# A change to a kernel

A Trainium2 kernel in raw Bass for eight cores. Each change is traced through the code before it is run; then its result is given, and at the end why.

## The inputs

From the reference program:

~~~python
kernel_name = 'mk_prb_d1_jaxref_2048_597602'
def setup_inputs(seed: int = 0):
    np.random.seed(seed)
    _w = jnp.asarray
    def _L0_attn_setup():
        import jax, jax.numpy as jnp
        import numpy as np
        HIDDEN = 2048
        NUM_HEADS = 16
        HEAD_DIM = HIDDEN // NUM_HEADS
        RANK = 64
        BATCH = 1
        SEQ = 2048
        key = jax.random.key(seed)
        k1, k2, k3, k4, k5 = jax.random.split(key, 5)
        s_in = 0.02
        return {'hidden_states': jax.random.normal(k1, (BATCH, SEQ, HIDDEN), jnp.float32), 'Wq': jax.random.normal(k2, (RANK, HIDDEN), jnp.float32) * s_in, 'Wk': jax.random.normal(k3, (RANK, HIDDEN), jnp.float32) * s_in, 'Wv': jax.random.normal(k4, (HIDDEN, HIDDEN), jnp.float32) * s_in, 'Wo': jax.random.normal(k5, (HIDDEN, HIDDEN), jnp.float32) * s_in}
    _L0_attn_in = _L0_attn_setup()
    def _L0_ffn_setup():
        import jax, jax.numpy as jnp
        import numpy as np
        B, S, D, H = (4, 2048, 2048, 8192)
        def fwht(x):
            orig_shape = x.shape
            n = orig_shape[-1]
            x = x.reshape(-1, n)
            h = 1
            while h < n:
                xb = x.reshape(-1, n // (2 * h), 2, h)
                a = xb[:, :, 0, :]
                b = xb[:, :, 1, :]
                x = jnp.stack([a + b, a - b], axis=2).reshape(-1, n)
                h *= 2
            scale = jnp.asarray(1.0 / np.sqrt(n), dtype=x.dtype)
            return (x * scale).reshape(orig_shape)
        key = jax.random.key(seed)
        kx, k1, k2, k3 = jax.random.split(key, 4)
        x = jax.random.normal(kx, (B, S, D), dtype=jnp.float32)
        W1 = jax.random.normal(k1, (H, D), dtype=jnp.float32) * (1.0 / np.sqrt(D))
        W2 = jax.random.normal(k2, (D, H), dtype=jnp.float32) * (1.0 / np.sqrt(H))
        W3 = jax.random.normal(k3, (H, D), dtype=jnp.float32) * (1.0 / np.sqrt(D))
        return {'x': x, 'W1': W1, 'W2': W2, 'W3': W3}
    _L0_ffn_in = _L0_ffn_setup()
    _d = {
        "L0_attn_hidden_states": _L0_attn_in["hidden_states"],
        "L0_attn_Wq": _L0_attn_in["Wq"],
        "L0_attn_Wk": _L0_attn_in["Wk"],
        "L0_attn_Wv": _L0_attn_in["Wv"],
        "L0_attn_Wo": _L0_attn_in["Wo"],
        "L0_ffn_W1": _L0_ffn_in["W1"],
        "L0_ffn_W2": _L0_ffn_in["W2"],
        "L0_ffn_W3": _L0_ffn_in["W3"],
    }
    _x0 = _d["L0_attn_hidden_states"]
    _d["L0_attn_hidden_states"] = jax.random.normal(jax.random.fold_in(jax.random.key(seed), 1), (8, 2048, 2048), dtype=_x0.dtype)
    del _x0
    return _d
~~~

## The kernel

This version passes the check below. Parts that the changes do not touch are left out, as marked.

~~~python
import contextlib
import numpy as np
import ml_dtypes
import concourse.bass as bass
import concourse.mybir as mybir
from concourse.bass_utils import run_bass_kernel_spmd
F32 = mybir.dt.float32
BF16 = mybir.dt.bfloat16
AXX = mybir.AxisListType.X
AF = mybir.ActivationFunctionType
ALU = mybir.AluOpType
BF = ml_dtypes.bfloat16
EPS = 1e-5
KB = 1024
T, D, H, R = 2048, 2048, 8192, 64
DT, TT, HT = D // 128, T // 128, H // 128
NP = HT // 2
NU = 4 * NP
XO = [j + 8 * e for j in range(8) for e in range(2)]
POS = (2, 3, 1, 5, 4, 6, 7)
BANK = (0, 1, 2, 3, 0, 1, 3)
XBLK = {2: 0, 3: 1, 4: 2, 5: 3, 1: 4, 6: 5, 7: 6}
WRAW = {3: 0, 4: 3}
WSUM = {1: 0, 2: 1, 5: 2, 6: 3, 7: 4}
ABLK = {1: 5, 2: 4, 3: 0, 4: 1, 5: 6, 6: 2, 7: 3}
ATTBLK = {1: 5, 2: 4, 3: 0, 4: 3, 5: 6, 6: 2, 7: 1}
BBLK = {1: 2, 2: 0, 3: 5, 4: 6, 5: 1, 6: 4, 7: 3}
DPOS = (3, 5, 2, 4, 1, 6, 7)
DADD = {3: ((1, 1), (3, 1)), 5: ((1, 1), (0, -1)), 2: ((2, 1), (3, -1)), 4: ((2, 1), (0, 1)),
        1: ((0, 1), (3, 1)), 6: ((3, 1),), 7: ((0, -1),)}
DLAST = {5: 1, 4: 2, 6: 3, 7: 0}
DGRP = (4, 0, 1, 2, 3)
NGRP = 2 * 7 * 5
RING = 6
PAIR = (3, 1, 2, 0)
F1_UNITS, F2_UNITS = (2, 61), (64, 124)
def _hadamard(n):
    h = np.array([[1.0]], dtype=np.float64)
    while h.shape[0] < n:
        h = np.block([[h, h], [h, -h]])
    return h
def plan_first_stage():
    place, second, tenants, n = {}, {}, [0] * 4, 0
    def take(key, bufs):
        nonlocal n
        place[key] = (n, bufs[0], tenants[bufs[0]])
        second[key] = tenants[bufs[-1]]
        for b in bufs:
            tenants[b] += 1
        n += 1
    for dt in range(4):
        take(("wvo", 0, dt), [dt])
    rot = 0
    def turn(key):
        nonlocal rot
        take(key, [rot % 4])
        rot += 1
    for dt in range(4, DT):
        turn(("wvo", 0, dt))
        if dt >= 6:
            turn(("xt", dt - 6))
    for i in range(10, TT):
        turn(("xt", i))
        if i >= 11:
            turn(("u", 0, i - 11))
    turn(("qk", 0))
    turn(("qk", 1))
    for i in range(TT):
        take(("sc", i), [0, 1])
        take(("u", 0, i + 5) if i < 11 else ("wvo", 1, i - 7), [2 + i % 2])
    rot = 0
    for dt in range(9, DT):
        turn(("wvo", 1, dt))
    for dt in range(4):
        turn(("wvo", 1, dt))
    for i in range(TT):
        turn(("u", 1, i))
    return place, second, tenants, n
def plan_fold():
    at = [[[] for _ in range(7)] for _ in range(NU)]
    for first, (u0, u1) in ((0, F1_UNITS), (256, F2_UNITS)):
        for i in range(256):
            u, pos = divmod(i * 7 * (u1 - u0) // 256, 7)
            at[u0 + u][pos].append(first + i)
    return at
def build_program():
    nc = bass.Bass("TRN2", target_bir_lowering=False, dynamic_dma_scratch_size=1024)
    x = nc.dram_tensor("x", [T, D], F32, kind="ExternalInput").ap()
    wqk = nc.dram_tensor("wqk", [128, DT * 128], F32, kind="ExternalInput").ap()
    wo = nc.dram_tensor("wo", [2, DT, 128, 1024], F32, kind="ExternalInput").ap()
    wva = nc.dram_tensor("wva", [DT, 128, 512], F32, kind="ExternalInput").ap()
    wvb_ = nc.dram_tensor("wvb_", [DT - 4, 128, DT * 128], F32, kind="ExternalInput").ap()
    w1 = nc.dram_tensor("w1", [NP, 128, 4096], F32, kind="ExternalInput").ap()
    w3 = nc.dram_tensor("w3", [NP, 128, 4096], F32, kind="ExternalInput").ap()
    w2 = nc.dram_tensor("w2", [2 * HT, 128, 1024], F32, kind="ExternalInput").ap()
    h128c = nc.dram_tensor("h128", [128, 128], BF16, kind="ExternalInput").ap()
    h64c = nc.dram_tensor("h64", [128, 64], BF16, kind="ExternalInput").ap()
    idc = nc.dram_tensor("identc", [128, 128], BF16, kind="ExternalInput").ap()
    fconst = nc.dram_tensor("fconst", [128, 2], F32, kind="ExternalInput").ap()
    out = nc.dram_tensor("out", [T, D], F32, kind="ExternalOutput").ap()
    s_t1 = nc.dram_tensor("s_t1", [2 * HT, 2, 64, 2, 512], BF16, kind="Internal").ap()
    s_as = nc.dram_tensor("s_as", [7, 1024, 1024], BF16, kind="Internal").ap()
    s_hs = nc.dram_tensor("s_hs", [7, 2, 128, NP, 512], BF16, kind="Internal").ap()
    s_ws = nc.dram_tensor("s_ws", [7, 128, NP + 8, 1024], BF16, kind="Internal").ap()
    t1_rows = s_t1.rearrange("(h a) c t e x -> a c (t e) h x", h=2)
    as_rows = s_as.rearrange("i p j -> p i j")
    hs_rows = s_hs.rearrange("i s p k t -> s k p i t")
    ws_rows = s_ws.rearrange("i p k d -> k p i d")
    place, second, s1_tenants, s1_tiles = plan_first_stage()
    fold_at = plan_fold()
    stack = contextlib.ExitStack()
    def sem(name):
        return stack.enter_context(nc.semaphore(name))
    const_in, wqk_in = sem("const_in"), sem("wqk_in")
    wo_in = [sem(f"wo_in{i}") for i in range(4)]
    wva_in = [sem(f"wva_in{i}") for i in range(8)]
    wv_in = [sem(f"wv_in{i}") for i in range(2)]
    x_in = [sem(f"x_in{i}") for i in range(3)]
    wo_cast, wva_cast, wv_cast, wva_done = sem("wo_cast"), sem("wva_cast"), sem("wv_cast"), sem("wva_done")
    ln_stats, ln_mean, ln_sd, ln_rstd, ln_bias, ln_norm = (
        sem("ln_stats"), sem("ln_mean"), sem("ln_sd"), sem("ln_rstd"), sem("ln_bias"), sem("ln_norm"))
    s1_full = sem("s1_full")
    s1_free = [sem(f"s1_free{b}") for b in range(4)]
    negm_done, sum_done, recip_done, a_done, as_done = (
        sem("negm_done"), sem("sum_done"), sem("recip_done"), sem("a_done"), sem("as_done"))
    a_out = [sem("a_out0"), sem("a_out1")]
    us_done = sem("us_done")
    u_out = [sem("u_out0"), sem("u_out1")]
    xs_done = sem("xs_done")
    raw_in = [sem(f"raw_in{i}") for i in range(4)]
    wsum = sem("wsum")
    up_full, rcopy, comb, silu_done, hsum = (
        sem("up_full"), sem("rcopy"), sem("comb"), sem("silu_done"), sem("hsum"))
    hid_out = [sem("hid_out0"), sem("hid_out1")]
    w2_in = [sem(f"w2_in{i}") for i in range(8)]
    fold_full, ev1, ev2, fsum = (
        sem("fold_full"), sem("ev1"), sem("ev2"), sem("fsum"))
    t1_out = [sem(f"t1_out{i}") for i in range(4)]
    t1_in = [sem(f"t1_in{i}") for i in range(3)]
    ws_out = [sem("ws_out0"), sem("ws_out1")]
    da_in = [sem(f"da_in{i}") for i in range(RING)]
    db_in = [sem(f"db_in{i}") for i in range(RING)]
    grp_done, pair_full, acc_add = sem("grp_done"), sem("pair_full"), sem("acc_add")
    xr_in = [sem(f"xr_in{i}") for i in range(4)]
    o_out = [sem(f"o_out{i}") for i in range(4)]
    def sbuf(name, w, dt):
        return stack.enter_context(nc.sbuf_tensor(name, [128, w], dt))
    ident = sbuf("ident", 128, BF16)
    cH = sbuf("cH", 128, BF16)
    cH64 = sbuf("cH64", 64, BF16)
    fcb = sbuf("fcb", 2, F32)
    stat6 = sbuf("stat6", 2 * 24, F32)
    mv = sbuf("mv", 4, F32)
    sd = sbuf("sd", 2, F32)
    rstd = sbuf("rstd", 2, F32)
    nbias = sbuf("nbias", 2, F32)
    negm = sbuf("negm", 2, F32)
    asum = sbuf("asum", 4, F32)
    atot = sbuf("atot", 2, F32)
    arcp = sbuf("arcp", 2, F32)
    ps = stack.enter_context(nc.psum_tensor("ps", [128, 4096], F32))
    def at(name, kb, w, dt):
        return nc.alloc_sbuf_tensor_at(name, [128, w], dt, offset=3 * KB + kb * KB)
    xq = at("xq", 0, 7 * 8192, BF16)
    wob = at("wob", 64, DT * 1024, BF16)
    wof = at("wof", 96, 4 * 1024, F32)
    wvf = at("wvf", 112, 2 * 2048, F32)
    wvb = at("wvb", 128, 2 * 2048, BF16)
    wvo = [at("wvo_lo", 136, 8 * 1024, BF16), at("wvo_hi", 200, 8 * 1024, BF16)]
    xbuf = at("xbuf", 152, 3 * D, F32)
    xnbuf = at("xnbuf", 176, 2 * D, BF16)
    wqkb = at("wqkb", 216, DT * 128, BF16)
    qf = at("qf", 152, T, BF16)
    kf = at("kf", 156, T, BF16)
    abuf = at("abuf", 160, 4 * T, BF16)
    asb = at("asb", 176, 3 * 1024, BF16)
    usb = at("usb", 184, 16 * 512, BF16)
    raw = [at(f"raw{i}", kb, 4 * 1024, BF16) for i, kb in enumerate((112, 120, 128, 172))]
    sil = at("sil", 136, 4 * 512, F32)
    lin = at("lin", 144, 2 * 512, F32)
    rbuf = at("rbuf", 148, 2 * 512, F32)
    wset = [at("wset0", 152, 5 * 1024, BF16), at("wset1", 162, 5 * 1024, BF16)]
    hid = at("hid", 180, 16 * 512, BF16)
    w2b = at("w2b", 196, 8 * 1024, BF16)
    t1ev = at("t1ev", 212, 4 * 1024, BF16)
    t1b = at("t1b", 196, 3 * 1024, BF16)
    wsb = at("wsb", 202, 2 * 9 * 512, BF16)
# ... lines 188 to 192 left out
    def cols(t, k, w):
        return t[:, k * w:(k + 1) * w]
    def buf(b):
        return ps[:, b * 1024:(b + 1) * 1024]
    def bank(b):
        return ps[:, b * 512:(b + 1) * 512]
    def blocks(t, w=512):
        return t[:].rearrange("p (s x) -> p s x", x=w)
    def full(key):
        return place[key][0] + 1
    def nslot(total, ring, s):
        return len(range(s, total, ring))
    def wvo_at(dt):
        return wvo[dt // 8][:, (dt % 8) * 1024:(dt % 8 + 1) * 1024]
    def folds(u):
        return [f for of in fold_at[u] for f in of] if 0 <= u < NU else []
# ... lines 209 to 214 left out
    for i in range(TT):
        _, b, before = place["xt", i]
        xt_freed[b] = max(xt_freed.get(b, 0), before + 1)
    def ubank(u, pos):
        return (4 * u + BANK[pos]) % 6
    GATE = {"t": 1, "c12": 2, "w": 3, "c22": 4, "c11": 5}
    LIN = {"t": 1, "c12": 2, "h12": 3, "w": 4, "h21": 5, "c22": 6, "h22": 7, "c11": 8, "h11": 9}
    def step(u, what):
        return (u // 2) * 14 + (5 + LIN[what] if u % 2 else GATE[what])
    def up(u, pos):
        return 7 * u + pos + 1
    def last_unit(p, m):
        return 4 * (p - 1) + 2 + m
    def adds(n, tt):
        k, of = divmod(n, 7)
        whole = sum(len(DADD[i]) for i in DPOS)
        return 4 * (k * whole + sum(len(DADD[i]) for i in DPOS[:of])) + (tt + 1) * len(DADD[DPOS[of]])
    with nc.Block() as block:
        @block.sync
        def _(eng):
            def load_wo(hf, k):
                n = hf * DT + k
                if n >= 4:
                    eng.wait_ge(wo_cast, n - 3)
                eng.dma_start(out=cols(wof, n % 4, 1024), in_=wo[hf, k]).then_inc(wo_in[n % 4], 16)
            def load_wv(n):
                hf, i = divmod(n, 12) if n < 24 else (1, n - 24 + 12)
                if n == 0:
                    eng.wait_ge(wva_cast, 12)
                if n == 1:
                    eng.wait_ge(wva_cast, 16)
                if n >= 2:
                    eng.wait_ge(wv_cast, n - 1)
                src = wvb_[i] if i < 12 else wva[(i - 12) * 4:(i - 11) * 4].rearrange("k p c -> p k c")
                eng.dma_start(out=cols(wvf, n % 2, 2048), in_=src).then_inc(wv_in[n % 2], 16)
            def load_x(i):
                if i >= 3:
                    eng.wait_ge(ln_norm, i - 2)
                t = XO[i]
                eng.dma_start(out=cols(xbuf, i % 3, D), in_=x[t * 128:(t + 1) * 128, :]).then_inc(x_in[i % 3], 16)
# ... lines 255 to 280 left out
            def load_t1(n):
                if n == 0:
                    eng.wait_ge(fold_full, 512)
                    for s in range(4):
                        eng.wait_ge(t1_out[s], 16 * 32)
                if n >= 3:
                    eng.wait_ge(fold_full, 512 + 2 * (n - 3) + 2)
                a, c = (n // 4) + NP * (n % 2), (n // 2) % 2
                eng.dma_start(out=cols(t1b, n % 3, 1024).rearrange("p (h x) -> p h x", h=2),
                              in_=t1_rows[a, c]).then_inc(t1_in[n % 3], 16)
            def store_hid(g):
                p, q = divmod(g, 2)
                eng.wait_ge(hsum, 3 * (g + 1))
                eng.dma_start(out=hs_rows[q, p], in_=blocks(hid)[:, 1 + 7 * q:8 + 7 * q, :]).then_inc(hid_out[q], 16)
            def load_group(n):
# ... lines 296 to 319 left out
                else:
                    for j in range(8):
                        eng.dma_start(out=cols(da[slot], j, 512),
                                      in_=s_as[ATTBLK[m], s * 512:(s + 1) * 512, j * 128:(j + 1) * 128],
                                      transpose=True).then_inc(da_in[slot], 16)
            for u in range(NU):
                if u == NU - 2:
# ... lines 327 to 343 left out
        def _(eng):
            def cast_wo(hf, k):
                n = hf * DT + k
                if hf == 1 and k == 0:
                    eng.wait_ge(s1_full, full(("wvo", 0, DT - 1)))
                eng.wait_ge(wo_in[n % 4], 16 * (n // 4 + 1))
                eng.tensor_copy(out=cols(wob, k, 1024), in_=cols(wof, n % 4, 1024)).then_inc(wo_cast, 1)
            def cast_wv(n):
                eng.wait_ge(wv_in[n % 2], 16 * (n // 2 + 1))
                if n == 0:
                    eng.wait_ge(wva_done, 12)
                if n == 1:
                    eng.wait_ge(s1_full, full(("wvo", 0, 3)))
                if 2 <= n < 26:
                    eng.wait_ge(s1_full, full(("wvo", (n - 2) // 12, 4 + (n - 2) % 12)))
                if n >= 26:
                    eng.wait_ge(wva_done, 15 + n - 25)
                eng.tensor_copy(out=cols(wvb, n % 2, 2048), in_=cols(wvf, n % 2, 2048)).then_inc(wv_cast, 1)
# ... lines 362 to 371 left out
            def load_raw(n):
                if n == 0:
                    eng.wait_ge(wv_cast, 28)
                    eng.wait_ge(s1_full, full(("wvo", 1, 3)))
                if n == 3:
                    eng.wait_ge(as_done, 5 * 8)
                    for b in range(2):
                        eng.wait_ge(a_out[b], 32 * 4)
                if n >= 4:
                    eng.wait_ge(up_full, up(last_unit((n - 4) // 2 + 1, n % 2), 4))
                eng.dma_start(out=raw[n % 4][:], in_=(w1, w3)[n % 2][n // 2]).then_inc(raw_in[n % 4], 16)
            def load_w2(n):
                if n == 0:
                    eng.wait_ge(s1_full, s1_tiles)
                    for b in range(2):
                        eng.wait_ge(u_out[b], 16 * 8)
                if n >= 8:
                    eng.wait_ge(fold_full, 4 * (n - 8) + 4)
                eng.dma_start(out=cols(w2b, n % 8, 1024), in_=w2[n]).then_inc(w2_in[n % 8], 16)
# ... lines 391 to 418 left out
        def _(eng):
# ... lines 420 to 428 left out
                eng.bn_aggr(out=mv[:, b * 2:b * 2 + 2], in_=stat6[:, b * 24:(b + 1) * 24]).then_inc(ln_mean, 1)
                eng.wait_ge(ln_sd, i + 1)
                eng.reciprocal(out=rstd[:, b:b + 1], in_=sd[:, b:b + 1]).then_inc(ln_rstd, 1)
                eng.wait_ge(ln_rstd, i + 1)
                eng.wait_ge(ln_mean, i + 1)
                eng.scalar_tensor_tensor(out=nbias[:, b:b + 1], in0=mv[:, b * 2:b * 2 + 1], scalar=-1.0,
                                         in1=rstd[:, b:b + 1], op0=ALU.mult, op1=ALU.mult).then_inc(ln_bias, 1)
            def evict_wvo(hf, dt):
                n, b, _ = place["wvo", hf, dt]
                eng.wait_ge(s1_full, n + 1)
                eng.tensor_copy(out=wvo_at(dt), in_=buf(b)).then_inc(s1_free[b], 1)
            evict_wvo(0, 0)
            evict_wvo(0, 2)
            for i in range(12):
                layernorm(i)
                evict_wvo(0, 4 + i)
            for i in range(12, TT):
                layernorm(i)
            def u_sums(hf, j):
                n, b, before = place["u", hf, 2 * j + 1]
                g = hf * 8 + j
                base = 1 + 7 * (g % 2)
                eng.wait_ge(s1_free[b], before + 1)
                n, b, before = place["u", hf, 2 * j]
                eng.wait_ge(s1_free[b], before + 1)
                right_sums(blocks(usb), base, 0, 15, us_done)
            def right_sums(v, base, b12, b21, done):
                eng.tensor_tensor(out=v[:, base + 2:base + 4, :], in0=v[:, base:b21 + 1:b21 - base, :],
                                  in1=v[:, base + 1:base + 2, :].to_broadcast([128, 2, 512]),
                                  op=ALU.add).then_inc(done, 1)
                eng.tensor_tensor(out=v[:, base + 4, :], in0=v[:, base, :], in1=v[:, b12, :],
                                  op=ALU.add).then_inc(done, 1)
                eng.tensor_tensor(out=v[:, base + 5, :], in0=v[:, b12, :], in1=v[:, base + 1, :],
                                  op=ALU.subtract).then_inc(done, 1)
                eng.tensor_tensor(out=v[:, base + 6, :], in0=v[:, b21, :], in1=v[:, base, :],
                                  op=ALU.subtract).then_inc(done, 1)
            def softmax_end(i):
                e = i % 2
                eng.wait_ge(s1_free[1], second["sc", i] + 1)
                eng.wait_ge(s1_free[0], place["sc", i][2] + 1)
                eng.tensor_tensor(out=atot[:, e:e + 1], in0=asum[:, 2 * e:2 * e + 1], in1=asum[:, 2 * e + 1:2 * e + 2],
                                  op=ALU.add).then_inc(sum_done, 1)
                eng.wait_ge(sum_done, i + 1)
                eng.reciprocal(out=arcp[:, e:e + 1], in_=atot[:, e:e + 1]).then_inc(recip_done, 1)
                eng.wait_ge(recip_done, i + 1)
                rows = cols(abuf, i % 4, T)
                eng.tensor_scalar(out=rows, in0=rows, scalar1=arcp[:, e:e + 1],
                                  scalar2=None, op0=ALU.mult).then_inc(a_done, 1)
            def a_sums(j):
                v, o = blocks(abuf, 1024)[:, 4 * (j % 2):4 * (j % 2) + 4, :], blocks(asb, 1024)
                eng.wait_ge(a_done, 2 * j + 2)
                if j >= 1:
                    eng.wait_ge(a_out[(j - 1) % 2], 32 * ((j - 1) // 2 + 1))
                eng.tensor_tensor(out=o[:, 0, :], in0=v[:, 2, :], in1=v[:, 3, :], op=ALU.add).then_inc(as_done, 1)
                eng.tensor_tensor(out=o[:, 1, :], in0=v[:, 0, :], in1=v[:, 3, :], op=ALU.add).then_inc(as_done, 1)
                eng.tensor_tensor(out=o[:, 2, :], in0=v[:, 0, :], in1=v[:, 1, :], op=ALU.add).then_inc(as_done, 1)
                eng.wait_ge(as_done, 5 * j + 3)
                eng.tensor_tensor(out=v[:, 1, :], in0=v[:, 3, :], in1=v[:, 1, :], op=ALU.subtract).then_inc(as_done, 1)
                eng.tensor_tensor(out=v[:, 2, :], in0=v[:, 2, :], in1=v[:, 0, :], op=ALU.subtract).then_inc(as_done, 1)
            u_sums(0, 0)
            u_sums(0, 1)
            for i in range(TT):
                eng.wait_ge(s1_full, full(("sc", i)))
                eng.reduce_max(out=negm[:, i % 2:i % 2 + 1], in_=ps[:, 0:T], axis=AXX,
                               negate=True).then_inc(negm_done, 1)
                if i >= 1:
                    softmax_end(i - 1)
                if i >= 1 and i % 2 == 0:
                    a_sums(i // 2 - 1)
                if i in (1, 3, 5, 7, 9, 11):
                    u_sums(0, 2 + (i - 1) // 2)
                if i in (12, 14):
                    evict_wvo(1, i - 8)
            softmax_end(TT - 1)
            a_sums(7)
            for dt in range(8, DT, 2):
                evict_wvo(1, dt)
            evict_wvo(1, 0)
            evict_wvo(1, 2)
            def xquarter(i, d):
                return xq[:, i * 8192 + d * 1024:i * 8192 + (d + 2) * 1024]
            eng.wait_ge(s1_full, full(("wvo", 1, 3)))
            for b, before in xt_freed.items():
                eng.wait_ge(s1_free[b], before)
            for dst, p0, p1 in ((4, 0, 3), (5, 0, 1), (6, 2, 3)):
                for d in range(0, 8, 2):
                    eng.tensor_tensor(out=xquarter(dst, d), in0=xquarter(p0, d), in1=xquarter(p1, d),
                                      op=ALU.add).then_inc(xs_done, 1)
            xcol = xq[:].rearrange("p (i d t) -> p i d t", i=7, d=8)
            def w_sums(s, part):
                p, m = divmod(s, 2)
                v, o = blocks(raw[s % 4], 1024), blocks(wset[m], 1024)
                if p >= 1:
                    eng.wait_ge(up_full, up(last_unit(p, m), (2, 3, 6)[part]))
                if part == 0:
                    eng.wait_ge(raw_in[s % 4], 16 * (s // 4 + 1))
                    eng.tensor_tensor(out=o[:, 0:2, :], in0=v[:, 0:3:2, :],
                                      in1=v[:, 3:4, :].to_broadcast([128, 2, 1024]), op=ALU.add).then_inc(wsum, 1)
                if part == 1:
                    eng.tensor_tensor(out=o[:, 2, :], in0=v[:, 0, :], in1=v[:, 1, :], op=ALU.add).then_inc(wsum, 1)
                if part == 2:
                    eng.tensor_tensor(out=o[:, 3:5, :], in0=v[:, 2:4, :], in1=v[:, 0:2, :],
                                      op=ALU.subtract).then_inc(wsum, 1)
            for j in range(8):
                if j == 5:
                    for b in range(2):
                        eng.wait_ge(a_out[b], 32 * 4)
                    for s in range(2):
                        for part in range(3):
                            w_sums(s, part)
                u_sums(1, j)
                eng.wait_ge(s1_full, full(("u", 1, 2 * j + 1)))
                if j == 0:
                    eng.wait_ge(xs_done, 12)
                t = slice(j * 128, (j + 1) * 128)
                eng.tensor_tensor(out=xcol[:, 1, :, t], in0=xcol[:, 1, :, t], in1=xcol[:, 3, :, t],
                                  op=ALU.subtract).then_inc(xs_done, 1)
                eng.tensor_tensor(out=xcol[:, 2, :, t], in0=xcol[:, 2, :, t], in1=xcol[:, 0, :, t],
                                  op=ALU.subtract).then_inc(xs_done, 1)
            def fold_sums(n):
                eng.wait_ge(ev2, 4 * n + 4)
                right_sums(blocks(wsb), 9 * (n % 2) + 1, 9 * (n % 2), 9 * (n % 2) + 8, fsum)
            summed = 0
            def due(u, pos):
                nonlocal summed
                if u % 4 == 3 and u + 1 < NU:
                    w_sums(2 * (u // 4 + 1), pos // 2)
                if u % 4 == 0 and 4 <= u < NU:
                    w_sums(2 * (u // 4) + 1, pos // 2)
                while summed < 2 * NP and quad_end[summed] < 7 * u + pos:
                    fold_sums(summed)
                    summed += 1
# ... lines 561 to 629 left out
            for n in range(14):
                m = DPOS[n % 7]
                for tt in range(4):
# ... lines 633 to 638 left out
                    for qd, sign in DADD[m]:
                        dst = acc[qd * 4 + tt]
                        eng.tensor_tensor(out=dst[:], in0=dst[:], in1=buf(PAIR[tt]),
                                          op=ALU.add if sign > 0 else ALU.subtract).then_inc(acc_add, 1)
        @block.scalar
        def _(eng):
            for k in range(DT):
                eng.wait_ge(wva_in[k % 8], 16 * (k // 8 + 1))
                if k >= 8:
                    eng.wait_ge(wva_done, k - 7)
                eng.activation(out=cols(wvb, k % 8, 512), in_=cols(wvf, k % 8, 512), func=AF.Copy).then_inc(wva_cast, 1)
            def evict_wvo(hf, dt):
                n, b, _ = place["wvo", hf, dt]
                eng.wait_ge(s1_full, n + 1)
                eng.activation(out=wvo_at(dt), in_=buf(b), func=AF.Copy).then_inc(s1_free[b], 1)
            def evict_xt(i):
                n, b, _ = place["xt", i]
                th, c = divmod(XO[i], 8)
                eng.wait_ge(s1_full, n + 1)
                eng.activation(out=xq[:, 0:32768].rearrange("p (dh th d t) -> p dh th d t", dh=2, th=2, d=8)[
                                   :, :, th, :, c * 128:(c + 1) * 128],
                               in_=buf(b).bitcast(BF16).rearrange("p (dh d t) -> p dh d t", dh=2, d=8),
                               func=AF.Copy).then_inc(s1_free[b], 1)
            def evict_u(hf, i):
                n, b, before = place["u", hf, i]
                j, e = divmod(i, 2)
                g = hf * 8 + j
                base = 1 + 7 * (g % 2)
                v = blocks(usb)
                eng.wait_ge(s1_full, n + 1)
                if g >= 1:
                    eng.wait_ge(us_done, 4 * g)
                if g >= 2:
                    eng.wait_ge(u_out[g % 2], 16 * (g // 2))
                dst = v[:, base + 1:16:14 - base, :] if e else v[:, 0:base + 1:base, :]
                eng.activation(out=dst, in_=buf(b).rearrange("p (s x) -> p s x", x=512),
                               func=AF.Copy).then_inc(s1_free[b], 1)
            def store_u(hf, j):
                g = hf * 8 + j
                eng.wait_ge(us_done, 4 * g + 4)
                eng.dma_start(out=ws_rows[NP + j, :, :, hf * 512:(hf + 1) * 512],
                              in_=blocks(usb)[:, 1 + 7 * (g % 2):8 + 7 * (g % 2), :]).then_inc(u_out[g % 2], 16)
            evict_wvo(0, 1)
            evict_wvo(0, 3)
            eng.wait_ge(const_in, 64)
            for i in range(TT):
                b = i % 2
                eng.wait_ge(ln_mean, i + 1)
                eng.activation(out=sd[:, b:b + 1], in_=mv[:, b * 2 + 1:b * 2 + 2], func=AF.Sqrt,
                               bias=fcb[:, 0:1]).then_inc(ln_sd, 1)
                eng.wait_ge(ln_bias, i + 1)
                if i >= 2:
                    eng.wait_ge(s1_full, full(("xt", i - 2)))
                eng.activation(out=cols(xnbuf, b, D), in_=cols(xbuf, i % 3, D), func=AF.Identity,
                               scale=rstd[:, b:b + 1], bias=nbias[:, b:b + 1]).then_inc(ln_norm, 1)
                if i >= 2:
                    evict_xt(i - 2)
                if i >= 13:
                    evict_u(0, i - 13)
            evict_xt(TT - 2)
            evict_u(0, 3)
            store_u(0, 0)
            evict_xt(TT - 1)
            evict_u(0, 4)
            store_u(0, 1)
            for w in range(2):
                n, b, _ = place["qk", w]
                eng.wait_ge(s1_full, n + 1)
                eng.activation(out=qf[0:R, w * 1024:(w + 1) * 1024], in_=buf(b)[0:R, :], func=AF.Copy)
                eng.activation(out=kf[0:R, w * 1024:(w + 1) * 1024], in_=buf(b)[R:2 * R, :],
                               func=AF.Copy).then_inc(s1_free[b], 1)
            def store_a(j):
                eng.wait_ge(as_done, 5 * j + 5)
                r = slice(j * 128, (j + 1) * 128)
                eng.dma_start(out=as_rows[r, 0:4, :], in_=blocks(abuf, 1024)[:, 4 * (j % 2):4 * (j % 2) + 4, :]
                              ).then_inc(a_out[j % 2], 16)
                eng.dma_start(out=as_rows[r, 4:7, :], in_=blocks(asb, 1024)).then_inc(a_out[j % 2], 16)
            for i in range(TT):
                j, e = i // 2, i % 2
                if i >= 3 and e == 1:
                    store_a(j - 1)
                eng.wait_ge(negm_done, i + 1)
                if j >= 2:
                    eng.wait_ge(a_out[j % 2], 32 * (j // 2))
                for q in range(2):
                    eng.activation(out=abuf[:, (i % 4) * T + q * 1024:(i % 4) * T + (q + 1) * 1024], in_=buf(q),
                                   func=AF.Exp, bias=negm[:, e:e + 1],
                                   accum_out=asum[:, 2 * e + q:2 * e + q + 1]).then_inc(s1_free[q], 1)
                if i < 11:
                    evict_u(0, i + 5)
                    if i % 2 == 1:
                        store_u(0, 2 + (i - 1) // 2)
                elif i % 2 == 0:
                    evict_wvo(1, i - 7)
            store_u(0, 7)
            store_a(7)
            for dt in range(9, DT, 2):
                evict_wvo(1, dt)
            evict_wvo(1, 1)
            evict_wvo(1, 3)
            for i in range(TT):
                evict_u(1, i)
                if i % 2 == 1 and i >= 3:
                    store_u(1, i // 2 - 1)
            store_u(1, 7)
            def copy_r2(u):
                eng.wait_ge(up_full, up(u, 0))
                if u >= 1:
                    eng.wait_ge(comb, step(u - 1, "c22"))
                eng.activation(out=cols(rbuf, 0, 512), in_=bank(ubank(u, 0)), func=AF.Copy).then_inc(rcopy, 1)
            def copy_r3(u):
                eng.wait_ge(up_full, up(u, 1))
                eng.activation(out=cols(rbuf, 1, 512), in_=bank(ubank(u, 1)), func=AF.Copy).then_inc(rcopy, 1)
            def silu_c21(u):
                eng.wait_ge(comb, step(u, "w"))
                eng.activation(out=cols(sil, 0, 512), in_=bank(ubank(u, 4)), func=AF.Silu).then_inc(silu_done, 1)
            def silu_rest(u):
                eng.wait_ge(comb, step(u, "c11"))
                eng.activation(out=sil[:, 512:2048], in_=sil[:, 512:2048], func=AF.Silu).then_inc(silu_done, 1)
            def fold_evict(f):
                eng.wait_ge(fold_full, 4 * (f // 2) + 4 if f < 256 else f + 257)
                src = bank(6 + f % 2)
                if f < 256:
                    n = f // 2
                    if f % 2 == 0 and n >= 4:
                        eng.wait_ge(t1_out[n % 4], 16 * (n // 4))
                    if f == 0:
                        for b in range(2):
                            eng.wait_ge(u_out[b], 16 * 8)
                    eng.activation(out=t1ev[:, (n % 4) * 1024 + (f % 2) * 512:(n % 4) * 1024 + (f % 2 + 1) * 512],
                                   in_=src, func=AF.Copy).then_inc(ev1, 1)
                else:
                    n, j = divmod(f - 256, 4)
# ... lines 772 to 776 left out
                    if f == 256:
                        for s in range(4):
                            eng.wait_ge(t1_out[s], 16 * 32)
                    eng.activation(out=blocks(wsb)[:, base + (0, 1, 8, 2)[j], :], in_=src, func=AF.Copy,
                                   scale=float(1.0 / np.sqrt(H))).then_inc(ev2, 1)
            def store_t1(n):
                eng.wait_ge(ev1, 2 * n + 2)
                t, c = divmod(n, 2)
                eng.dma_start(out=s_t1[:, c, t].rearrange("p e x -> p (e x)"), in_=cols(t1ev, n % 4, 1024)).then_inc(t1_out[n % 4], 16)
            def store_ws(n):
                p, c = divmod(n, 2)
                eng.wait_ge(fsum, 4 * n + 4)
                eng.dma_start(out=ws_rows[p, :, :, c * 512:(c + 1) * 512],
                              in_=blocks(wsb)[:, 9 * (n % 2) + 1:9 * (n % 2) + 8, :]).then_inc(ws_out[n % 2], 16)
            def fold_evicts(u, pos):
                for f in fold_at[u][pos]:
                    fold_evict(f)
                    if f < 256 and f % 2 == 0 and f >= 2:
                        store_t1(f // 2 - 1)
                    if f == 255:
                        store_t1(127)
                    if f >= 260 and f % 4 == 1:
                        store_ws((f - 256) // 4 - 1)
# ... lines 800 to 826 left out
        def _(eng):
            def take(key):
                n, b, before = place[key]
                if before:
                    eng.wait_ge(s1_free[b], before)
                return b
            def wvo_mm(b, lhs, k, first, last):
                for o in range(2):
                    mm = eng.matmul(ps[:, b * 1024 + o * 512:b * 1024 + (o + 1) * 512], lhs,
                                    wob[:, k * 1024 + o * 512:k * 1024 + (o + 1) * 512], start=first, stop=last)
                return mm
            def do_wvo(hf, dt):
                n = hf * 12 + dt - 4
                eng.wait_ge(wv_cast, n + 1)
                b = take(("wvo", hf, dt))
                for k in range(DT):
                    if hf == 1 and dt == 4:
                        eng.wait_ge(wo_cast, DT + k + 1)
                    mm = wvo_mm(b, wvb[:, (n % 2) * 2048 + k * 128:(n % 2) * 2048 + (k + 1) * 128], k,
                                k == 0, k == DT - 1)
                mm.then_inc(s1_full, 1)
            def do_xt(i):
                eng.wait_ge(ln_norm, i + 1)
                b = take(("xt", i))
                pb = buf(b).bitcast(BF16)
                for d in range(DT):
                    mm = eng.transpose(pb[:, d * 128:(d + 1) * 128],
                                       xnbuf[:, (i % 2) * D + d * 128:(i % 2) * D + (d + 1) * 128], ident[:])
                mm.then_inc(s1_full, 1)
            def xtile(d, t):
                o = ((d // 8) * 2 + t // 8) * 8192 + (d % 8) * 1024 + (t % 8) * 128
                return xq[:, o:o + 128]
            def do_u(hf, i):
                b = take(("u", hf, i))
                for d in range(DT):
                    for o in range(2):
                        mm = eng.matmul(ps[:, b * 1024 + o * 512:b * 1024 + (o + 1) * 512], xtile(d, XO[i]),
                                        wvo_at(d)[:, o * 512:(o + 1) * 512], start=(d == 0), stop=(d == DT - 1))
                mm.then_inc(s1_full, 1)
            for dt in range(4):
                take(("wvo", 0, dt))
            for k in range(DT):
                eng.wait_ge(wva_cast, k + 1)
                eng.wait_ge(wo_cast, k + 1)
                for dt in range(4):
                    mm = wvo_mm(dt, wvb[:, (k % 8) * 512 + dt * 128:(k % 8) * 512 + (dt + 1) * 128], k,
                                k == 0, k == DT - 1)
                    if k == DT - 1:
                        mm.then_inc(s1_full, 1)
                if k < DT - 1:
                    mm.then_inc(wva_done, 1)
            eng.wait_ge(const_in, 64)
            for dt in range(4, DT):
                do_wvo(0, dt)
                if dt >= 6:
                    do_xt(dt - 6)
            def wvo_evicted(hf):
                for dt in range(DT):
                    _, b, before = place["wvo", hf, dt]
                    eng.wait_ge(s1_free[b], before + 1)
            for i in range(10, TT):
                do_xt(i)
                if i == 11:
                    wvo_evicted(0)
                if i >= 11:
                    for e in (i - 11,):
                        _, b, before = place["xt", e]
                        eng.wait_ge(s1_free[b], before + 1)
                    do_u(0, i - 11)
            for b, before in xt_freed.items():
                eng.wait_ge(s1_free[b], before)
            eng.wait_ge(wqk_in, 16)
            for w in range(2):
                b = take(("qk", w))
                for d in range(DT):
                    for o in range(2):
                        c = ((d // 8) * 2 + w) * 8192 + (d % 8) * 1024 + o * 512
                        mm = eng.matmul(ps[:, b * 1024 + o * 512:b * 1024 + (o + 1) * 512], cols(wqkb, d, 128),
                                        xq[:, c:c + 512], start=(d == 0), stop=(d == DT - 1))
                mm.then_inc(s1_full, 1)
            for i in range(TT):
                if i == 0:
                    for w in range(2):
                        _, b, before = place["qk", w]
                        eng.wait_ge(s1_free[b], before + 1)
                before = place["sc", i][2]
                eng.wait_ge(s1_free[0], before)
                eng.wait_ge(s1_free[1], second["sc", i])
                t = XO[i]
                for o in range(4):
                    mm = eng.matmul(ps[:, o * 512:(o + 1) * 512], qf[0:R, t * 128:(t + 1) * 128],
                                    kf[0:R, o * 512:(o + 1) * 512], start=True, stop=True)
                mm.then_inc(s1_full, 1)
                if i < 11:
                    do_u(0, i + 5)
                else:
                    do_wvo(1, i - 7)
            for dt in range(9, DT):
                do_wvo(1, dt)
            for dt in range(4):
                take(("wvo", 1, dt))
            for kq in range(4):
                n = 24 + kq
                eng.wait_ge(wv_cast, n + 1)
                for dt in range(4):
                    for k in range(kq * 4, kq * 4 + 4):
                        c = (n % 2) * 2048 + (k % 4) * 512 + dt * 128
                        mm = wvo_mm(place["wvo", 1, dt][1], wvb[:, c:c + 128], k, k == 0, k == DT - 1)
                    if kq == 3:
                        mm.then_inc(s1_full, 1)
                if kq < 3:
                    mm.then_inc(wva_done, 1)
            wvo_evicted(1)
            for i in range(TT):
                do_u(1, i)
            def do_fold(f):
                if f == 0:
                    eng.wait_ge(s1_free[3], s1_tenants[3])
                if f >= 258:
                    eng.wait_ge(ev2, f - 257)
                elif f >= 256:
                    eng.wait_ge(ev1, f - 1)
                elif f >= 2:
                    eng.wait_ge(ev1, f)
                if f < 256:
                    n = f // 2
                    eng.wait_ge(w2_in[n % 8], 16 * (n // 8 + 1))
                    for h in range(2):
                        for e in range(2):
                            c = (n % 8) * 1024 + h * 512
                            eng.matmul(bank(6 + e)[64 * h:64 * h + 64, :], cH64[64 * e:64 * e + 64, :],
                                       w2b[64 * e:64 * e + 64, c:c + 512], start=True, stop=True,
                                       tile_position=(64 * e, 64 * h)).then_inc(fold_full, 1)
                else:
                    n, j = divmod(f - 256, 4)
                    row, right = ((0, 1), (0, 0), (1, 0), (1, 1))[j]
                    l = 2 * n + row
                    eng.wait_ge(t1_in[l % 3], 16 * (l // 3 + 1))
                    lhs, c = cH, (l % 3) * 1024 + (0 if right else 512)
                    eng.matmul(bank(6 + f % 2), lhs[:], t1b[:, c:c + 512], start=True, stop=True).then_inc(fold_full, 1)
            def product(u, pos):
                p, q, m = u // 4, (u // 2) % 2, u % 2
                s = 2 * p + m
                if q == 0:
                    if pos in (0, 2):
                        eng.wait_ge(wsum, 3 * s + 1)
                    if pos in (1, 4):
                        eng.wait_ge(raw_in[s % 4], 16 * (s // 4 + 1))
                    if pos == 3:
                        eng.wait_ge(wsum, 3 * s + 2)
                    if pos >= 5:
                        eng.wait_ge(wsum, 3 * s + 3)
                if u == 0 and pos == 0:
                    eng.wait_ge(xs_done, 20)
# ... lines 981 to 1008 left out
                for d in range(8):
                    mm = eng.matmul(bank(ubank(u, pos)),
                                    lhs[:, c * 1024 + d * 128:c * 1024 + (d + 1) * 128],
                                    xq[:, XBLK[i] * 8192 + d * 1024 + q * 512:XBLK[i] * 8192 + d * 1024 + (q + 1) * 512],
                                    start=(d == 0 and pos < 4), stop=(d == 7), skip_group_check=True)
                mm.then_inc(up_full, 1)
            for u in range(NU):
                for pos in range(7):
# ... lines 1017 to 1020 left out
            for n in range(NGRP):
# ... lines 1022 to 1025 left out
                for tt in range(4):
# ... lines 1027 to 1033 left out
                    for kk in range(8):
                        for c in range(2):
                            mm = eng.matmul(ps[:, PAIR[tt] * 1024 + c * 512:PAIR[tt] * 1024 + (c + 1) * 512],
                                            da[slot][:, kk * 512 + tt * 128:kk * 512 + (tt + 1) * 128],
                                            db[slot][:, kk * 1024 + c * 512:kk * 1024 + (c + 1) * 512],
                                            start=(i == 0 and kk == 0), stop=(i == 4 and kk == 7))
                    if i == 4:
                        mm.then_inc(pair_full, 1)
                if i < 4:
                    mm.then_inc(grp_done, 1)
    stack.close()
    return nc
def kernel(L0_attn_hidden_states, L0_attn_Wq, L0_attn_Wk, L0_attn_Wv, L0_attn_Wo,
           L0_ffn_W1, L0_ffn_W2, L0_ffn_W3):
    x = np.ascontiguousarray(np.asarray(L0_attn_hidden_states, dtype=np.float32))
    B = x.shape[0]
    nc = build_program()
    def up_pieces(w):
        w = np.asarray(w, np.float32).reshape(2, NP, 128, 2, 8, 128)
        return np.ascontiguousarray(w.transpose(1, 5, 0, 3, 4, 2)).reshape(NP, 128, 4096)
# ... lines 1054 to 1057 left out
    common = {
# ... lines 1059 to 1066 left out
        "h64": np.tile(_hadamard(64), (2, 1)).astype(BF),
        "identc": np.eye(128).astype(BF),
        "fconst": np.tile(np.array([[EPS, 0.0]], np.float32), (128, 1)),
# ... lines 1070 to 1074 left out
~~~

## The check

Each version is built for the chip and then run in the instruction-level simulator with its race detector on. The run must end, and the outputs must be finite and agree with the reference within bounds. A version can fail by a data race, a semaphore race, a deadlock, NaN or inf, wrong values, a read of memory that it has not written, or a refusal by the build. The simulator fills memory that was never written with NaN and refuses most reads of bytes that still belong to an earlier tile.

## Change 1, to the kernel above

~~~diff
--- before.py
+++ after.py
@@ -47,7 +47,7 @@
         second[key] = tenants[bufs[-1]]
         for b in bufs:
             tenants[b] += 1
-        n += 1
+        n += key[0] != "sc"
     for dt in range(4):
         take(("wvo", 0, dt), [dt])
     rot = 0
@@ -123,6 +123,7 @@
     s1_free = [sem(f"s1_free{b}") for b in range(4)]
     negm_done, sum_done, recip_done, a_done, as_done = (
         sem("negm_done"), sem("sum_done"), sem("recip_done"), sem("a_done"), sem("as_done"))
+    qk_twice, sc_full = sem("qk_twice"), sem("sc_full")
     a_out = [sem("a_out0"), sem("a_out1")]
     us_done = sem("us_done")
     u_out = [sem("u_out0"), sem("u_out1")]
@@ -487,8 +488,14 @@
                 eng.tensor_tensor(out=v[:, 2, :], in0=v[:, 2, :], in1=v[:, 0, :], op=ALU.subtract).then_inc(as_done, 1)
             u_sums(0, 0)
             u_sums(0, 1)
+            for w in range(2):
+                n, b, _ = place["qk", w]
+                eng.wait_ge(s1_full, n + 1)
+                eng.tensor_copy(out=qf[R:2 * R, w * 1024:(w + 1) * 1024], in_=buf(b)[0:R, :]).then_inc(qk_twice, 1)
+                eng.tensor_copy(out=kf[R:2 * R, w * 1024:(w + 1) * 1024],
+                                in_=buf(b)[R:2 * R, :]).then_inc(qk_twice, 1)
             for i in range(TT):
-                eng.wait_ge(s1_full, full(("sc", i)))
+                eng.wait_ge(sc_full, 4 * i + 4)
                 eng.reduce_max(out=negm[:, i % 2:i % 2 + 1], in_=ps[:, 0:T], axis=AXX,
                                negate=True).then_inc(negm_done, 1)
                 if i >= 1:
@@ -909,14 +916,16 @@
                     for w in range(2):
                         _, b, before = place["qk", w]
                         eng.wait_ge(s1_free[b], before + 1)
+                    eng.wait_ge(qk_twice, 4)
                 before = place["sc", i][2]
                 eng.wait_ge(s1_free[0], before)
                 eng.wait_ge(s1_free[1], second["sc", i])
                 t = XO[i]
                 for o in range(4):
-                    mm = eng.matmul(ps[:, o * 512:(o + 1) * 512], qf[0:R, t * 128:(t + 1) * 128],
-                                    kf[0:R, o * 512:(o + 1) * 512], start=True, stop=True)
-                mm.then_inc(s1_full, 1)
+                    r = R * (o % 2)
+                    eng.matmul(ps[:, o * 512:(o + 1) * 512], qf[r:r + R, t * 128:(t + 1) * 128],
+                               kf[r:r + R, o * 512:(o + 1) * 512], start=True, stop=True,
+                               tile_position=(r, 0)).then_inc(sc_full, 1)
                 if i < 11:
                     do_u(0, i + 5)
                 else:
~~~

### Trace

1. Hunks in order.
 - `plan_first_stage`: `n += key[0] != "sc"`; the sixteen "sc" keys no longer advance the index, so every later `place[...][0]` and `s1_tiles` drop.
 - New semaphores `qk_twice` and `sc_full`.
 - Vector: four `tensor_copy` per-half evictions of the qk PSUM tiles into partitions 64..127 of `qf` and `kf`, each incrementing `qk_twice`; the score wait becomes `sc_full >= 4 * i + 4`.
 - Tensor: a wait `qk_twice >= 4` before score tile 0; score matmuls alternate row tiles 0 and 64 and each increments `sc_full`, with `s1_full` no longer incremented for scores.

2. Index arithmetic. Before the scores the keys are 16 wvo, 16 xt, 5 u and 2 qk, so n = 39. Key ("sc", 0) receives 39 without advancing, and ("u", 0, 5) receives 39 too. On the tensor queue qk 1 brings `s1_full` to 39, score 0 adds nothing, and `do_u(0, 5)` brings it to 40, which is what `evict_u(0, 5)` waits for with `n + 1`. A middle trip, i = 11: wvo(1, 4) has index 50, and 39 + 11 u tiles give 50 before it, 51 after it. The last key has index 32 + 16 + 32 + 2 - 1 = 81, so `s1_tiles` is 82 and the tensor queue makes 82 increments. `load_w2`'s wait on `s1_tiles` is reachable. The count is consistent.

3. Tenants. `tenants`, `second` and place's third field still change for "sc". Scalar's exp still does `.then_inc(s1_free[q], 1)` once per score tile for buffers 0 and 1, so all `before` values match as earlier. Any use of `full(("sc", i))` in left-out lines cannot be examined; the printed use is replaced.

4. `sc_full`. Each score tile adds 4, so vector waits for 4, 8, ..., 64. Could the value 4 arrive before all four banks are written? The two row tiles can run concurrently, but the TensorE page of the Trainium skill states that MATMULs complete in program order, so the fourth increment implies the first three. Single incrementer, monotone wait: no ambiguity.

5. Row tiles. For o = 0, 1, 2, 3, r is 0, 64, 0, 64. Operand partitions start at r, matching `tile_position=(r, 0)`, and K = 64, M = 128, N = 512. Do different row tiles hit one bank at once? Output o goes to bank o, so the four go to banks 0, 1, 2, 3, each used once per tile. The next score tile reuses them only after `s1_free[0]` and `s1_free[1]` waits. Each matmul has start and stop set, so there is no shared group.

6. Upper operands. `qf[64:128]` receives Q from `buf(b)[0:R]`, and `kf[64:128]` receives K from `buf(b)[R:2 * R]`, over columns w * 1024. That is the same mapping as scalar's lower copy. Tensor waits `qk_twice >= 4`, all four copies, before the first read. Values are therefore the same as before.

7. SBUF aliasing. `qf` and `kf` lie at 152 and 156 KiB, over `xbuf` (152 to 176). Could a copy overwrite `xbuf` still being normalised? The copy waits for qk 0 on `s1_full`; that matmul follows `do_xt(15)`, which waited `ln_norm >= 16`. All normalising reads are done. Later, vector writes `wset0` (152 to 162) over these bytes in `w_sums`, after its own `sc_full >= 64` wait; ordered too.

8. PSUM reuse. The rotating count before qk is 12 + 10 + 6 + 5 = 33, so qk 0 is in buffer 1 (banks 2, 3) and qk 1 in buffer 2 (banks 4, 5). Score 0 overwrites banks 2 and 3, and u(0, 5) overwrites buffer 2; both come after the `qk_twice >= 4` wait. No write reaches a bank still being read.

9. Deadlock. Vector's `u_sums(0, 1)` needs u 0..3 evicted; scalar does this before its qk copies. Tensor reaches qk without needing vector's new copies. Vector then makes `qk_twice` 4, tensor proceeds. No cycle.

10. Concurrent access. Vector waits `eng.wait_ge(s1_full, n + 1)` and reads `buf(b)[0:R, :]`. Scalar has an identical `eng.wait_ge(s1_full, n + 1)` for the same key and reads `buf(b)[0:R, :]`, then `buf(b)[R:2 * R, :]`. What orders the two engines? Scalar increments `s1_free[b]` only after its second copy, and vector does not wait for it; vector increments `qk_twice`, and only tensor waits for it. Nothing orders them.

11. Timing at w = 0. Scalar's previous work is `evict_u(0, 4)`, whose tile ends before the qk matmuls start; vector's is `u_sums(0, 1)`, on older tiles. Both are likely parked on the value 38 for the 32 qk matmuls and released by the same increment. Both then read banks 2 and 3, partitions 0..63. The PSUM page of the Trainium skill says ScalarE and VectorE reads of one bank and quadrant at once raise `PSUM_COLLISION`, reads against reads included, and return wrong data. At w = 1 the same pair occurs on banks 4 and 5. Whether the simulator's detector also counts two reads as a conflict is not shown by the code; the rule itself is broken.

12. The printed first stage shows contrasting pairs: `reduce_max` finishes and increments `negm_done` before scalar's exp reads banks 0 to 3, and the evictions of wvo(0, 0) to wvo(0, 3) by the two engines use different buffers. No such separation exists for the new copies.

13. Weighing. Indices, semaphores, aliasing, row tiles and values all hold. The one defect is the unordered scalar and vector access to the qk PSUM banks, expected on any ordinary schedule. The forecast is a PSUM bank conflict, reported as a race; the doubt is whether a read against a read counts.

Verdict before the run: it fails with a data race (chance of passing: 45 in 100).

### Result

The version failed with a data race.

~~~text
PsumBankConflict: PSUM bank conflict (core 0): DVE READ(ps) and the earlier Activation READ(ps) both use PSUM bank 2, partitions 0-31, and nothing orders them: the earlier instruction is Activation instruction #74 and engine DVE is only synchronized with Activation instructions through #71.
Prior Instruction I-5977 : ACT Activation out=[dt.bfloat16@qf_53_set:[[2048, 64], [1, 1024]]] in=[dt.float32@ps_set+1024:[[4096, 64], [1, 1024]], 0, 1, 0] func=ActivationFunctionType.Copy 
Current Instruction I-1807 : DVE TensorCopy out=[dt.bfloat16@qf_53_set+131072:[[2048, 64], [1, 1024]]] in=[dt.float32@ps_set+1024:[[4096, 64], [1, 1024]]]  update:S[qk_twice]++1
~~~

## Trying a fix

Step 10 found this fault: DVE instruction I-1807, the `qf` copy at w = 0, reads bank 2 unordered against Activation #74, while DVE knows only through #71. A repair can order both pairs; scalar's existing `s1_free[b]` increment can do it.

~~~diff
--- before.py
+++ after.py
@@ -490,6 +490,7 @@
             u_sums(0, 1)
             for w in range(2):
-                n, b, _ = place["qk", w]
+                n, b, before = place["qk", w]
                 eng.wait_ge(s1_full, n + 1)
+                eng.wait_ge(s1_free[b], before + 1)
                 eng.tensor_copy(out=qf[R:2 * R, w * 1024:(w + 1) * 1024], in_=buf(b)[0:R, :]).then_inc(qk_twice, 1)
                 eng.tensor_copy(out=kf[R:2 * R, w * 1024:(w + 1) * 1024],
~~~

The added wait holds each vector pair until scalar's second copy of that buffer is done. Scalar needs nothing from those vector copies first, so no cycle arises. The next increments of `s1_free[1]` and `s1_free[2]` come after `negm_done`, hence after the waits, so the counts stay unambiguous. `qk_twice >= 4` still guards reuse. What remains is a fault hidden behind the first one, perhaps in the row tiles or left-out lines; that seems unlikely. Chance of passing: 88 in 100.

The patched version passed the check.

The run confirms that waiting for `s1_free[b]` ends the bank conflict; the patched version was not run on a chip. The patch cures the fault and gives up the overlap of the two engines' copies of one tile. Scalar could instead wait for `qk_twice` before its copies. No run tested the w = 1 wait alone.

## Why change 1 failed

The deciding rule, from the PSUM page of the Trainium skill, is that two engines may not be on one bank and 32-partition quadrant at once, reads included. Before the change only Scalar read the qk tiles, and Tensor waited for `s1_free` before overwriting them.

A chip would be harmed whenever the reads overlap: the page reports error status and wrong data for Scalar and Vector reads together. That was not run for this kernel.

The trace in hindsight. The forecast was right, and by the real cause. Step 10 decided it, by asking what orders Scalar's and Vector's reads of one qk tile; step 11 gave the banks and partitions. Step 11 misses one thing: after `evict_u(0, 4)` Scalar also runs `store_u(0, 1)`, which waits for `us_done >= 8` from Vector's `u_sums(0, 1)`. That wait comes before both engines' copies of the qk tiles and does not order them.

The result settles the doubt in steps 11 and 13: the checker counts a read against a read. No message shows the w = 1 pair on banks 4 and 5; the patched version orders that pair too. Step 3 left open other uses of the score index in left-out lines, and none stopped the patched version from passing. The row tiles, the shared indices and `sc_full` stay in it, so the simulator accepted them there.

To carry over. When a change adds a second engine's read or write of a PSUM bank that another engine also uses, check that waits order the two, directly or through another engine, or that their partitions lie in different 32-partition quadrants of the bank. Two waits for the same semaphore value release both engines and order neither.
